# A change to a kernel

A Trainium2 kernel in raw Bass. Each change is traced through the code before it is run; then its result is given, and at the end why.

## The inputs

From the reference program:

~~~python
kernel_name = 'mk_hybrid_d2_jaxref_r8_23c0ad'
~~~

The reference program's inputs, by name, type and shape:

~~~text
L0_attn_a_x: float32 [16, 256, 128]
L0_attn_a_Wq: float32 [128, 1024]
L0_attn_a_Wk: float32 [128, 1024]
L0_attn_a_Wv: float32 [128, 1024]
L0_attn_a_Wo: float32 [1024, 128]
L0_attn_a_bo: float32 [128]
L0_attn_b_W_kqv: float32 [128, 384]
L0_attn_b_m: float32 [16, 1, 1]
L0_ffn_gate_w: float32 [128, 8]
L0_ffn_w1: float32 [8, 128, 512]
L0_ffn_w2: float32 [8, 512, 128]
L1_attn_a_Wqa: float32 [128, 64]
L1_attn_a_Wqb: float32 [64, 128]
L1_attn_a_Wkva: float32 [128, 32]
L1_attn_a_Wkvb: float32 [32, 64]
L1_attn_a_Wout: float32 [128, 128]
L1_attn_a_bout: float32 [128]
L1_attn_b_Wa: float32 [128, 128]
L1_attn_b_Wx: float32 [128, 128]
L1_attn_b_ba: float32 [128]
L1_attn_b_bx: float32 [128]
L1_attn_b_Lam: float32 [128]
L1_ffn_g_info: float32 [12, 2, 128]
L1_ffn_W_qkv: float32 [128, 384]
L1_ffn_W_proj: float32 [128, 128]
L1_ffn_b_proj: float32 [128]
~~~

## The kernel

This version passes the check below. Parts that the changes do not touch are left out, as marked.

~~~python
from contextlib import ExitStack
import concourse.bass as bass
from concourse import mybir
F32 = mybir.dt.float32
BF16 = mybir.dt.bfloat16
I32 = mybir.dt.int32
ALU = mybir.AluOpType
ACT = mybir.ActivationFunctionType
AX = mybir.AxisListType
P = 128
NB = 16
S = 256
NT = S // P
TILES = NB * NT
C = 128
H = 16
EPS = 1e-5
BIG = 1e30
D8 = C // H
# ... lines 20 to 23 left out
        self.sem, self.batch = sem, batch
        self.base, self.k, self.turn = 0, 0, None
    def add(self, n=1):
# ... lines 27 to 32 left out
        self.base, self.k, self.turn = self.base + self.k, 0, turn
    def leave(self, turns):
        assert self.k == 2 * self.batch, (self.sem, self.k, 2 * self.batch)
        self.base, self.k, self.turn = self.base + turns * self.k, 0, None
def wait(eng, sem, value):
    if isinstance(value, int) and value <= 0:
        return
    eng.wait_ge(sem, value)
def batches(eng, tallies, step, units=NB):
    step(-1, 1, True, False, False)
    step(0, 0, True, True, False)
    turns = (units - 2) // 2
# ... lines 45 to 53 left out
class Chain:
    def __init__(self, eng, sem, batch=0, settled=None):
        self.eng, self.t, self.settled = eng, Tally(sem, batch), settled
    def done(self, ins):
        ins.then_inc(self.t.sem, 1)
        self.eng.wait_ge(self.t.sem, self.t.add())
        if self.settled is not None:
            self.eng.sem_inc(self.settled, 1)
# ... lines 62 to 65 left out
def load(nc, K, loads):
    with ExitStack() as ctx:
# ... lines 68 to 70 left out
        own = nc.alloc_semaphore(name="pool_own")
# ... lines 72 to 76 left out
        turned = K.Mb[0][0:16].bitcast(BF16)
# ... lines 78 to 80 left out
        def _(sp):
            for n in range(parts):
                tiles = slice(n * TILES // parts, (n + 1) * TILES // parts)
# ... lines 84 to 140 left out
def norm_stats(K, s, split=False):
    me, ve, mo, vo = (K.moments[:, :, i] for i in (1, 2, 4, 5))
    def on_vector(dve):
        own = s["stat_dve"]
        dve.tensor_tensor(K.mean[:], me, mo, ALU.add).then_inc(own, 1)
        dve.tensor_tensor(K.spread[:], me, mo, ALU.subtract).then_inc(own, 1)
        dve.tensor_tensor(K.var[:], ve, vo, ALU.add).then_inc(own, 1)
        dve.wait_ge(own, 3)
        dve.tensor_scalar(K.mean[:], K.mean[:], 0.5, None, ALU.mult).then_inc(own, 1)
        dve.scalar_tensor_tensor(K.spread[:], K.spread[:], 0.25, K.spread[:], ALU.mult, ALU.mult).then_inc(own, 1)
        dve.tensor_scalar(K.var[:], K.var[:], 1.0 / C, EPS, ALU.mult, ALU.add).then_inc(own, 1)
        dve.wait_ge(own, 6)
        dve.tensor_tensor(K.var[:], K.var[:], K.spread[:], ALU.add).then_inc(s["var_ready"], 1)
        if not split:
            finish(dve)
    def finish(dve):
        own = s["stat_dve"]
        dve.wait_ge(s["rstd_ready"], 1)
        dve.reciprocal(K.rstd[:], K.rstd[:]).then_inc(own, 1)
        dve.wait_ge(own, 7)
        dve.scalar_tensor_tensor(K.shift[:], K.mean[:], -1.0, K.rstd[:], ALU.mult, ALU.mult).then_inc(s["norm_ready"], 1)
    def on_scalar(act):
        act.wait_ge(s["var_ready"], 1)
        act.activation(K.rstd[:], K.var[:], ACT.Sqrt).then_inc(s["rstd_ready"], 1)
    return ((on_vector, finish) if split else on_vector), on_scalar
# ... lines 166 to 170 left out
PAIRS = H // 2
# ... lines 172 to 228 left out
def narrow_attention(nc, K, kind, name, W):
# ... lines 230 to 233 left out
    REG, RH = K.REG, K.REG * H
# ... lines 235 to 239 left out
    with ExitStack() as ctx:
        ctx.enter_context(nc.cleanup_on_exit())
        def sb(n, shape, dt=F32):
            return ctx.enter_context(nc.sbuf_tensor(f"{name}_{n}", shape, dt))
# ... lines 244 to 253 left out
        shifted, spread = [s["shifted0"], s["shifted1"]], [s["spread0"], s["spread1"]]
        w = sb("w", [P, 4 if kind == "rope" else 2, C])
        xn = sb("xn", [P, 2, NT, C])
        xnt = sb("xnt", [P, 2, S])
# ... lines 258 to 278 left out
        if kind == "group":
# ... lines 280 to 282 left out
            negmax, sums, rsum = sb("negmax", [RH, 1]), sb("sums", [RH, 1]), sb("rsum", [RH, 1])
# ... lines 284 to 286 left out
        (stat_dve, finish_dve), stat_act = norm_stats(K, s, split=True)
        block = ctx.enter_context(nc.Block(name))
        fill, count = {}, [0, 0]
# ... lines 290 to 306 left out
        def _(sp):
# ... lines 308 to 323 left out
            for what, i, b in walk("sp"):
                par, turn = b % 2, b // 2
# ... lines 326 to 363 left out
        def _(pe):
# ... lines 365 to 384 left out
            for what, i, b in walk("pe"):
# ... lines 386 to 407 left out
                elif what == "max":
                    if i == 0:
                        if b == 0:
                            pe.wait_ge(s["rows"], ROWS_LANDED)
                            pe.wait_ge(s["weights"], 1)
                            wait(pe, s["set_act"], {"slope": 1, "group": 1, "rope": 2}[kind])
                        pe.wait_ge(landed[b % 2], LANDED * (b // 2 + 1))
                    wait(pe, s["maxed"], PAIRS * b + i)
# ... lines 416 to 431 left out
                elif what == "score":
                    if i == 0:
                        pe.wait_ge(spread[b % 2], 32 * (b // 2 + 1))
                    wait(pe, s["exps"], PAIRS * b + i)
# ... lines 436 to 450 left out
                elif what == "value":
                    if i == 0:
                        pe.wait_ge(drained[fill["v", b][0]], fill["v", b][1])
                    wait(pe, s["taken"], 2 * (b - 1) + i // 2 + 1)
# ... lines 455 to 471 left out
                elif what == "turnmax":
                    pe.wait_ge(s["split"], b + 1)
# ... lines 474 to 506 left out
        def _(act):
            stat_act(act)
            if kind == "slope":
                act.wait_ge(s["set_pe"], 1)
                act.activation(slope_rows[:], Tp[0:96, 0, :].bitcast(BF16)[:, 0:S], ACT.Copy).then_inc(s["set_act"], 1)
            if kind == "group":
                act.wait_ge(s["set_pe"], 1)
                act.activation(mask_rows[:], Tp[:, 0, :].bitcast(BF16)[:, 0:P], ACT.Copy).then_inc(s["set_act"], 1)
            if kind == "rope":
                act.wait_ge(s["set_pe"], 1)
                act.activation(wa[:], Tp[0:96, 0, 0:C], ACT.Copy).then_inc(s["set_act"], 1)
                act.wait_ge(s["set_pe"], 3)
                act.activation(angles[:].rearrange("p v s -> p (v s)"), Sp[:, 1, :], ACT.Copy).then_inc(s["set_act"], 1)
            act.wait_ge(s["norm_ready"], 1)
            for what, i, b in walk("act"):
                if what == "xn":
                    for t in range(NT):
                        tile = b * NT + t
                        ins = act.activation(xn[:, b % 2, t, :], K.X[:, tile, :], ACT.Identity, bias=K.shift[:, tile:tile + 1],
                                             scale=K.rstd[:, tile:tile + 1])
                    ins.then_inc(s["xn"], 1)
                elif what == "norm":
                    m, filling = fill["norm", b]
                    act.wait_ge(full[m], filling)
                    act.activation(xnt[:, b % 2, :], Mb[m][:, 0:S], ACT.Copy).then_inc(drained[m], 1)
                elif what == "qk":
                    m, filling = fill["qk", b]
                    act.wait_ge(full[m], filling)
                    wait(act, s["part"], 3 * (b - 1))
                    act.activation(qk[:, b % 2].rearrange("p a s -> p (a s)"), Mb[m][:], ACT.Copy).then_inc(drained[m], 1)
                elif what == "v":
                    m, filling = fill["v", b]
                    act.wait_ge(full[m], filling)
                    act.activation(va[:, b % KEEP, :, 0:HK, 0:D8],
                                   Mb[m][:, 0:NT * HK * D8].rearrange("p (t h d) -> p t h d", t=NT, d=D8), ACT.Copy).then_inc(drained[m], 1)
                elif what == "score":
                    act.wait_ge(s["scored"], PAIRS * b + i + 1)
                    wait(act, s["valued"], (PAIRS * b + i - AHEAD) // 2 + 1)
                    keys = S + P if causal else 2 * S
                    act.activation(pr[:, i % AHEAD, :, 0:keys], Tp[:, :, 0:keys], ACT.Exp).then_inc(s["exps"], 1)
                elif what == "take":
                    act.wait_ge(s["valued"], QUADS * b + 2 * i + 2)
                    act.activation(ot[:, i, :], Ob[i][:], ACT.Copy).then_inc(s["taken"], 1)
                elif what == "attn":
# ... lines 551 to 556 left out
                    act.activation(att_t[:, b % 2, first:S], Mb[m][:, first:S], ACT.Copy).then_inc(drained[m], 1)
# ... lines 558 to 561 left out
                elif what == "reg_turn":
                    m, filling = fill["reg_turn", b]
                    act.wait_ge(full[m], filling)
                    act.activation(pxt[:], Mb[m][:, 0:NT * RH], ACT.Copy).then_inc(drained[m], 1)
        @block.vector
        def _(dve):
            own = Chain(dve, s["dve_own"])
            stat_dve(dve)
            if kind == "slope":
# ... lines 571 to 574 left out
                ins.then_inc(s["weights"], 1)
            if kind == "group":
                for z, at in enumerate((W["q_at"], W["k_at"])):
                    dve.tensor_copy(w[:, z, :].rearrange("p (d z j) -> p d z j", d=D8, z=2),
                                    W["qk"][:, at:at + C].rearrange("p (j z d) -> p d z j", z=2, d=D8)).then_inc(s["dve_own"], 1)
                    own.t.add()
                own.done(dve.tensor_reduce(own16[:], K.ident[:].rearrange("p (d h) -> p h d", d=D8), AX.X, ALU.add))
                dve.tensor_copy(own_perm[:].rearrange("p (j z q) -> p z j q", z=2, q=REG),
                                own16[:].rearrange("p (z j) -> p z j", z=2).unsqueeze(3).to_broadcast([P, 2, PAIRS, REG])
                                ).then_inc(s["weights"], 1)
            if kind == "rope":
# ... lines 586 to 597 left out
                dve.tensor_copy(wv[:], Sp[:, 0, 32:64]).then_inc(s["weights"], 1)
            finish_dve(dve)
            def moments_of(b):
                for t in range(NT):
                    tile = b * NT + t
                    dve.bn_stats(K.moments[:, tile, :], K.X[:, tile, :]).then_inc(s["stats"], 1)
            for what, i, b in walk("dve"):
# ... lines 605 to 609 left out
                if what == "max":
                    dve.wait_ge(s["maxima"], PAIRS * b + i + 1)
                    if i == 0:
                        wait(dve, s["split"], b - 1)
# ... lines 614 to 619 left out
                elif what == "qk":
                    if b == 0:
                        dve.wait_ge(s["set_act"], 2)
                    wait(dve, s["summed"], b)
                    dve.tensor_tensor(by_cos[:], bank[:].rearrange("p (a s) -> p a s", a=2),
                                      angles[:, 0, :].unsqueeze(1).to_broadcast([P, 2, S]), ALU.mult).then_inc(drained[m], 1)
                elif what == "swapped":
                    dve.tensor_tensor(by_sin[:], bank[:].rearrange("p (a s) -> p a s", a=2),
                                      angles[:, 1, :].unsqueeze(1).to_broadcast([P, 2, S]), ALU.mult).then_inc(drained[m], 1)
                elif what == "turnmax":
                    wait(dve, shifted[b % 2], 16 * (b // 2))
                    dve.tensor_copy(rows[:, b % 2, :], bank[0:48].bitcast(BF16)[:, 0:S]).then_inc(drained[m], 1)
                elif what in ("turn0", "turn1"):
# ... lines 633 to 635 left out
                    dve.tensor_tensor(att[:, b % 2, :, 64 * k:64 * k + 64].rearrange("p t (h d) -> p t h d", d=D8), o[:, :, :, 0:D8],
                                      rc[:, k].unsqueeze(3).to_broadcast([P, NT, H // 2, D8]), ALU.mult).then_inc(drained[m], 1)
# ... lines 638 to 643 left out
                elif what == "attn" and kind == "group":
                    dve.wait_ge(s["reg_own"], 4 * b + 4)
                    dve.scalar_tensor_tensor(att_t[:, b % 2, 0:REG], bank[:, 0:REG], 0.5, reg[:, b % KEEP, :],
                                             ALU.mult, ALU.add).then_inc(s["reg_out"], 1)
                elif what == "project":
                    dve.wait_ge(s["biased"], b + 1)
                    x = K.X[:, NT * b:NT * b + NT, :]
# ... lines 651 to 653 left out
                elif what == "reg_scores":
                    dve.tensor_reduce(negmax[:], bank[0:RH, 0:S], AX.X, ALU.max, negate=True).then_inc(s["reg_own"], 1)
                elif what == "reg_sums":
                    dve.wait_ge(drained[fill["reg_scores", b][0]], fill["reg_scores", b][1])
                    dve.tensor_reduce(sums[:], px[:], AX.X, ALU.add).then_inc(s["reg_own"], 1)
                    dve.wait_ge(s["reg_own"], 4 * b + 2)
                    dve.reciprocal(rsum[:], sums[:]).then_inc(s["reg_own"], 1)
                    dve.wait_ge(s["reg_own"], 4 * b + 3)
                    dve.tensor_scalar(pxn[:], px[:], rsum[:], 0.5, ALU.mult, ALU.mult).then_inc(s["reg_probs"], 1)
                elif what == "reg_value":
                    dve.tensor_tensor(rblk[:], bank[:, 0:RH], K.own_head[:], ALU.mult).then_inc(drained[m], 1)
                    dve.wait_ge(drained[m], filling)
                    dve.tensor_reduce(reg[:, b % KEEP, :], rblk[:].rearrange("p (h q) -> p q h", q=REG), AX.X,
                                      ALU.add).then_inc(s["reg_own"], 1)
            dve.wait_ge(s["stats"], TILES)
        @block.gpsimd
        def _(pool):
            own = Chain(pool, s["pool_own"])
            if kind == "slope":
                m = K.slopes[:].rearrange("p (j z) -> p z j", z=2).unsqueeze(1).to_broadcast([P, NT, 2, PAIRS])
                pos = K.position[:].unsqueeze(2).unsqueeze(2).to_broadcast([P, NT, 2, PAIRS])
                for row in (0, 3):
                    own.done(pool.tensor_copy(slope[:], m))
                    if row == 3:
                        own.done(pool.tensor_tensor(slope[:], slope[:], pos, ALU.mult))
                        own.done(pool.tensor_scalar(slope[:], slope[:], -1.0, None, ALU.mult))
# ... lines 680 to 687 left out
            if kind == "rope":
                for v, table in enumerate((K.cos, K.sin)):
                    for z in range(2):
                        ins = pool.tensor_copy(angle_cols[:, :, v, 4 * z:4 * z + 4, :],
                                               table[:, :, 80 * z + 64:80 * z + 68].unsqueeze(3).to_broadcast([P, NT, 4, H]))
# ... lines 693 to 695 left out
            for what, i, b in walk("pool"):
                if what == "split":
# ... lines 698 to 702 left out
                        pool.wait_ge(drained[fill["turnmax", b - 2][0]], fill["turnmax", b - 2][1])
                    low = mx[:, b % 2, :, 0:NT, :]
                    to = [cols[:, b % 2, :, j].rearrange("p t z j -> p z t j") for j in range(3)]
                    own.done(pool.tensor_copy(to[0], low))
                    own.done(pool.tensor_tensor(mrest[:], low, to[0], ALU.subtract))
                    own.done(pool.tensor_copy(to[1], mrest[:]))
                    pool.tensor_tensor(to[2], mrest[:], to[1], ALU.subtract).then_inc(s["split"], 1)
                elif what == "parts":
                    if kind == "rope":
                        pool.wait_ge(drained[fill["swapped", b][0]], fill["swapped", b][1])
                        pool.wait_ge(drained[fill["qk", b][0]], fill["qk", b][1])
                        pool.tensor_tensor(qk[:, b % 2], by_cos[:], by_sin[:], ALU.add).then_inc(s["summed"], 1)
                        pool.wait_ge(s["summed"], b + 1)
                    else:
                        pool.wait_ge(drained[fill["qk", b][0]], fill["qk", b][1])
                    wait(pool, parted[b % 2], 96 * (b // 2))
                    pool.tensor_copy(parts[:, b % 2, 0], qk[:, b % 2]).then_inc(s["part"], 1)
                    pool.wait_ge(s["part"], 3 * b + 1)
                    own.done(pool.tensor_tensor(rest[:], qk[:, b % 2], parts[:, b % 2, 0], ALU.subtract))
                    pool.tensor_copy(parts[:, b % 2, 1], rest[:]).then_inc(s["part"], 1)
                    pool.wait_ge(s["part"], 3 * b + 2)
                    pool.tensor_tensor(parts[:, b % 2, 2], rest[:], parts[:, b % 2, 1], ALU.subtract).then_inc(s["part"], 1)
                elif what == "reg_v":
                    pool.wait_ge(drained[fill["v", b][0]], fill["v", b][1])
                    pool.tensor_copy(vplain[:].rearrange("p t (h d) -> p t h d", d=D8), va[:, b % KEEP, :, :, 0:D8]).then_inc(s["reg_v"], 1)
                elif what == "reg_q":
                    if b == 0:
                        pool.wait_ge(s["weights"], 1)
                    pool.tensor_tensor(qblk[:, b % 2].rearrange("p (h q) -> p h q", q=REG),
                                       qk[:, b % 2, 0, 0:REG].unsqueeze(1).to_broadcast([P, H, REG]),
                                       own_perm[:].rearrange("p (h q) -> p h q", q=REG), ALU.mult).then_inc(s["reg_q"], 1)
                elif what == "bias":
                    pool.wait_ge(s["xn"], b + 1)
                    x = K.X[:, NT * b:NT * b + NT, :]
                    pool.tensor_tensor(x, x, W["bias"].unsqueeze(1).to_broadcast([P, NT, C]), ALU.add).then_inc(s["biased"], 1)
def groups(nc, K, name, W):
    REG = K.REG
    with ExitStack() as ctx:
        ctx.enter_context(nc.cleanup_on_exit())
# ... lines 742 to 855 stand in the diff
            but_registers(first_q[:], first[:], 1.0)
            but_registers(first_k[:], first[:], 0.0)
# ... lines 858 to 900 stand in the diff
            dve.wait_ge(s["mm"], 1)
            own.done(dve.tensor_reduce(two[:], banks[4][0:2, 0:P], AX.X, ALU.max))
            dve.tensor_scalar(diag[:], K.ident[0:2, 0:2], two[:], None, ALU.mult).then_inc(s["spread"], 1)
            dve.wait_ge(s["all"], 1)
            own.done(dve.tensor_copy(both[:], banks[5][:, 0:2]))
            own.done(dve.tensor_tensor(span[:], both[:, 0:1], both[:, 1:2], ALU.add))
            own.done(dve.reciprocal(span[:], span[:]))
            own.done(dve.tensor_scalar(sim[:], sim[:], both[:, 0:1], span[:], ALU.add, ALU.mult))
            own.done(dve.tensor_scalar(first[:], sim[:], 0.9, None, ALU.is_gt))
            dve.tensor_scalar(second[:], first[:], -1.0, 1.0, ALU.mult, ALU.add).then_inc(s["pos"], 1)
            dve.wait_ge(s["pos"], 3)
            own.done(dve.tensor_scalar(K.mask[:, 0, :], first_q[:], -BIG, None, ALU.mult))
            own.done(dve.tensor_scalar(K.mask[:, 1, :], first_q[:], BIG, -BIG, ALU.mult, ALU.add))
            own.done(dve.tensor_copy(K.mask[:, 2, :], second_k[:]))
            own.done(dve.tensor_copy(K.mask[:, 3, :], first_k[:]))
E8 = 8
CAP = 2 * S // E8
HID = 512
HC = HID // P
def route(nc, K, name, W):
    with ExitStack() as ctx:
        ctx.enter_context(nc.cleanup_on_exit())
        def sb(n, shape, dt=F32):
            return ctx.enter_context(nc.sbuf_tensor(f"{name}_r_{n}", shape, dt))
        s = {n: nc.alloc_semaphore(name=f"{name}_r_{n}") for n in (
            "stat_dve", "var_ready", "rstd_ready", "norm_ready", "xn", "turned", "xnt", "logits", "copied",
            "less_max", "exps", "probs", "by_expert", "own", "slots", "by_token")}
        xn, xnt = sb("xn", [P, 2, NT, C]), sb("xnt", [P, 2, S])
        logit = sb("logit", [P, NT, NB, E8])
        greatest, total, inv = sb("greatest", [P, NT * NB]), sb("total", [P, NT * NB]), sb("inv", [P, NT * NB])
        work = [sb("work0", [P, S]), sb("work1", [P, S])]
        top, taken, place = sb("top", [P, 8]), sb("taken", [P, S]), sb("place", [P, S])
        zeros = sb("zeros", [P, S])
        stat_dve, stat_act = norm_stats(K, s)
        block = ctx.enter_context(nc.Block(name + "_r"))
        banks = K.banks
        turns = NB // 2
        @block.scalar
        def _(act):
            stat_act(act)
            act.wait_ge(s["norm_ready"], 1)
            def normed(n, par):
                for t in range(NT):
                    tile = bass.ds(n * NT + t, 1)
                    ins = act.activation(xn[:, par, t, :], K.X[:, tile, :].rearrange("p a c -> p (a c)"), ACT.Identity,
                                         bias=K.shift[:, tile], scale=K.rstd[:, tile])
                ins.then_inc(s["xn"], 1)
            def batch(n, par, count, more=True):
                act.wait_ge(s["turned"], count)
                act.activation(xnt[:, par, :], banks[par][:, 0:S], ACT.Copy).then_inc(s["xnt"], 1)
                if more:
                    normed(n + 2, par)
            normed(0, 0)
            normed(1, 1)
            with act.Fori(0, turns - 1) as i:
                batch(i * 2, 0, i * 2 + 1)
                batch(i * 2 + 1, 1, i * 2 + 2)
            batch(NB - 2, 0, NB - 1, False)
            batch(NB - 1, 1, NB, False)
# ... lines 960 to 962 left out
        def _(pe):
            def turn(par, count):
                pe.wait_ge(s["xn"], count)
                wait(pe, s["xnt"], count - 2)
                for t in range(NT):
                    ins = pe.transpose(banks[par][:, t * P:(t + 1) * P], xn[:, par, t, :], K.ident[:])
                ins.then_inc(s["turned"], 1)
            def batch(par, count, more=True):
                if more:
                    turn(1 - par, count + 1)
                pe.wait_ge(s["xnt"], count)
                wait(pe, s["copied"], count - 2)
                for t in range(NT):
                    ins = pe.matmul(banks[2 + par][:, t * E8:(t + 1) * E8], xnt[:, par, t * P:(t + 1) * P], W["gate"],
                                    start=True, stop=True)
                ins.then_inc(s["logits"], 1)
            turn(0, 1)
            batch(0, 1)
            batch(1, 2)
            with pe.Fori(1, turns - 1) as i:
                batch(0, i * 2 + 1)
                batch(1, i * 2 + 2)
            batch(0, NB - 1)
            batch(1, NB, False)
            pe.wait_ge(s["probs"], 1)
            for t in range(NT):
                ins = pe.transpose(banks[4][:, t * P:(t + 1) * P], K.prob[:, t].rearrange("p b e -> p (b e)"), K.ident[:])
            ins.then_inc(s["by_expert"], 1)
            pe.wait_ge(s["slots"], 1)
            for t in range(NT):
                ins = pe.transpose(banks[5][:, t * P:(t + 1) * P], place[:, t * P:(t + 1) * P], K.ident[:])
            ins.then_inc(s["by_token"], 1)
        @block.vector
        def _(dve):
            stat_dve(dve)
            def batch(n, par, count):
                dve.wait_ge(s["logits"], count)
                dve.tensor_copy(logit[:, :, bass.ds(n, 1), :], banks[2 + par][:, 0:NT * E8].rearrange(
                    "p (t a e) -> p t a e", a=1, e=E8)).then_inc(s["copied"], 1)
# ... lines 1002 to 1009 left out
            dve.wait_ge(s["copied"], NB)
# ... lines 1011 to 1017 left out
            dve.tensor_tensor(prob, prob, inv[:].unsqueeze(2).to_broadcast([P, NT * NB, E8]), ALU.mult).then_inc(s["probs"], 1)
# ... lines 1019 to 1048 left out
def experts(nc, K, name, W):
    U = 2
    UNITS = NB // U
    with ExitStack() as outer:
        outer.enter_context(nc.cleanup_on_exit())
        K.prob = outer.enter_context(nc.sbuf_tensor(f"{name}_prob", [P, NT, NB, E8], F32))
        K.slot = outer.enter_context(nc.sbuf_tensor(f"{name}_slot", [P, NT, NB, E8], F32))
        route(nc, K, name, W)
        ctx = outer
        def sb(n, shape, dt=F32):
            return ctx.enter_context(nc.sbuf_tensor(f"{name}_{n}", shape, dt))
# ... lines 1060 to 1064 left out
        xn = sb("xn", [P, 2, U, NT, C])
# ... lines 1066 to 1071 left out
        count_i, count = sb("count_i", [P, CAP], I32), sb("count", [P, CAP])
# ... lines 1073 to 1082 left out
        def _(pe):
# ... lines 1084 to 1087 left out
            def step(n, par, do_a, do_b, do_e):
                nxt = 1 - par
                for what, i in expert_schedule(do_a, do_b, do_e):
                    b, filling = bank_of(fill, what, i)
                    if b is not None:
                        bank = Mb[b]
                        wait(pe, drained[b], fill[b].value(1))
# ... lines 1095 to 1109 left out
                    elif what == "up":
# ... lines 1111 to 1113 left out
                        wait(pe, s["gelu"], up_t.add() - 2)
# ... lines 1115 to 1118 left out
                    elif what == "down":
                        if i % 4 == 0:
                            wait(pe, s["kept"], down_t.add() - 2)
# ... lines 1122 to 1137 left out
        def _(act):
# ... lines 1139 to 1141 left out
            def step(n, par, do_a, do_b, do_e):
                nxt = 1 - par
                for what, i in expert_schedule(do_a, do_b, do_e):
# ... lines 1145 to 1151 left out
                    elif what == "gather":
                        act.wait_ge(full[b], filling)
                        act.activation(xi[:, nxt, :, i, :], Mb[b][:].rearrange("p (e l) -> p e l", l=CAP),
                                       ACT.Copy).then_inc(drained[b], 1)
                    elif what == "up":
                        act.wait_ge(s["up"], up_t.add())
                        wait(act, s["down"], down_t.add() - 2)
# ... lines 1159 to 1161 left out
        def _(dve):
# ... lines 1163 to 1165 left out
            def step(n, par, do_a, do_b, do_e):
                nxt = 1 - par
                for what, i in expert_schedule(do_a, do_b, do_e):
# ... lines 1169 to 1184 left out
                    elif what == "add":
# ... lines 1186 to 1191 left out
                        for k in range(U * NT):
                            tile = bass.ds((n - 1) * U * NT + k, 1)
                            dve.bn_stats(K.moments[:, tile, :].rearrange("p a m -> p (a m)"),
                                         K.X[:, tile, :].rearrange("p a c -> p (a c)")).then_inc(s["stats"], 1)
# ... lines 1196 to 1200 left out
        def _(pool):
# ... lines 1202 to 1205 left out
            def step(n, par, do_a, do_b, do_e):
                nxt = 1 - par
                for what, i in expert_schedule(do_a, do_b, do_e):
                    if what == "onehot":
                        for u in range(U):
                            for t in range(NT):
                                pool.wait_ge(s["onehot"], onehot_t.add())
                                prob = K.prob[:, t, bass.ds((n + 1) * U + u, 1), :].rearrange("p a e -> p (a e)")
                                pool.tensor_tensor(gp[:, nxt, t, :, u, :], g[:, nxt, t, :, u, :],
                                                   prob.unsqueeze(2).to_broadcast([P, E8, CAP]), ALU.mult).then_inc(s["weighed"], 1)
            batches(pool, [onehot_t], step, UNITS)
def recurrent(nc, K, name, W):
    with ExitStack() as ctx:
        ctx.enter_context(nc.cleanup_on_exit())
        def sb(n, shape, dt=F32):
            return ctx.enter_context(nc.sbuf_tensor(f"{name}_{n}", shape, dt))
# ... lines 1222 to 1224 left out
        xn, xnt = sb("xn", [P, 2, NT, C]), sb("xnt", [P, 2, S])
        r, i_gate = sb("r", [P, NB, S]), sb("i_gate", [P, 2, S])
        ix, a, root = sb("ix", [P, NB, S]), sb("a", [P, NB, S]), sb("root", [P, NB, S])
# ... lines 1228 to 1230 left out
        stat_dve, stat_act = norm_stats(K, s)
        block = ctx.enter_context(nc.Block(name))
        banks = K.banks
        turns = NB // 2
        @block.scalar
        def _(act):
            act.wait_ge(s["lam"], 1)
            act.activation(soft[:, 0:1], lam[:, 0:1], ACT.Exp, scale=-1.0).then_inc(s["rate_own"], 1)
# ... lines 1239 to 1244 left out
            def normed(n, par):
                for t in range(NT):
                    tile = bass.ds(n * NT + t, 1)
                    ins = act.activation(xn[:, par, t, :], K.X[:, tile, :].rearrange("p a c -> p (a c)"), ACT.Identity,
                                         bias=K.shift[:, tile], scale=K.rstd[:, tile])
                ins.then_inc(s["xn"], 1)
            def batch(n, par, count, more=True):
                act.wait_ge(s["turned"], count)
                wait(act, s["inputs"], count - 2)
                act.activation(xnt[:, par, :], banks[par][:, 0:S], ACT.Copy).then_inc(s["xnt"], 1)
                if more:
                    normed(n + 2, par)
                act.wait_ge(s["gates"], count)
                act.activation(r[:, bass.ds(n, 1), :].rearrange("p a s -> p (a s)"), banks[2 + par][:, 0:S], ACT.Sigmoid, bias=W["ba"])
                act.activation(i_gate[:, par, :], banks[2 + par][:, S:2 * S], ACT.Sigmoid, bias=W["bx"]).then_inc(s["gated"], 1)
# ... lines 1260 to 1276 left out
        def _(pe):
# ... lines 1278 to 1280 left out
            def turn(par, count):
                pe.wait_ge(s["xn"], count)
                wait(pe, s["xnt"], count - 2)
                for t in range(NT):
                    ins = pe.transpose(banks[par][:, t * P:(t + 1) * P], xn[:, par, t, :], K.ident[:])
                ins.then_inc(s["turned"], 1)
            def batch(par, count, more=True):
                if more:
                    turn(1 - par, count + 1)
                pe.wait_ge(s["xnt"], count)
                wait(pe, s["gated"], count - 2)
                for w in range(2):
                    ins = pe.matmul(banks[2 + par][:, w * S:(w + 1) * S], wt[:, w, :], xnt[:, par, :], start=True, stop=True)
                ins.then_inc(s["gates"], 1)
# ... lines 1295 to 1314 left out
            dve.tensor_scalar(lam[:, 1:2], lam[:, 2:3], 0.0, None, ALU.max).then_inc(s["own"], 1)
# ... lines 1316 to 1319 left out
            dve.tensor_tensor(rate[:], lam[:, 1:2], soft[:, 1:2], ALU.add).then_inc(s["own"], 1)
            dve.wait_ge(s["own"], 3)
            dve.tensor_scalar(rate[:], rate[:], -8.0, None, ALU.mult).then_inc(s["rate"], 1)
            def batch(n, par, count):
                dve.wait_ge(s["gated"], count)
                dve.tensor_tensor(ix[:, bass.ds(n, 1), :].rearrange("p a s -> p (a s)"), i_gate[:, par, :], xnt[:, par, :],
                                  ALU.mult).then_inc(s["inputs"], 1)
# ... lines 1327 to 1379 left out
def wide_attention(nc, K, name, W):
    fills = [sum(b == m for banks in WIDE_BANK.values() for b in banks) for m in range(2)]
    with ExitStack() as ctx:
        ctx.enter_context(nc.cleanup_on_exit())
        def sb(n, shape, dt=F32):
            return ctx.enter_context(nc.sbuf_tensor(f"{name}_{n}", shape, dt))
# ... lines 1386 to 1390 left out
        xn, xnt = sb("xn", [P, 2, NT, C]), sb("xnt", [P, 2, S])
# ... lines 1392 to 1403 left out
        stat_dve, stat_act = norm_stats(K, s)
# ... lines 1405 to 1627 left out
def program(nc, A, out):
    K = Kept()
    K.REG = 5
    ctx = ExitStack()
    with ctx:
        def sb(n, shape, dt=F32):
            return ctx.enter_context(nc.sbuf_tensor(n, shape, dt))
        K.X = sb("x", [P, TILES, C])
        K.moments = sb("moments", [P, TILES, 6])
        K.mean, K.spread, K.var = sb("mean", [P, TILES]), sb("spread", [P, TILES]), sb("var", [P, TILES])
        K.rstd, K.shift = sb("rstd", [P, TILES]), sb("shift", [P, TILES])
        K.ident, K.ident16 = sb("ident", [P, P]), sb("ident16", [P, P], BF16)
        K.choose = sb("choose", [P, 192], BF16)
        K.corner_qk, K.corner_kq = sb("corner_qk", [P, 64], BF16), sb("corner_kq", [P, 64], BF16)
        K.position_i, K.position = sb("position_i", [P, NT], I32), sb("position", [P, NT])
        K.own_head = sb("own_head", [P, K.REG * H])
        K.not_first = sb("not_first", [64, K.REG * H], BF16)
        K.mask = sb("mask", [P, 4, TILES], BF16)
        K.va = sb("va", [P, KEEP, NT, H, 32])
        K.Sp, K.Tp = (ctx.enter_context(nc.psum_tensor(n, [P, 2, 512], F32)) for n in ("maxima", "scores"))
        banks = [K.Sp[:, 0, :], K.Sp[:, 1, :], K.Tp[:, 0, :], K.Tp[:, 1, :]]
        banks += [ctx.enter_context(nc.psum_tensor(f"bank{n}", [P, 512], F32)) for n in range(4, 8)]
        K.rows_dram = nc.dram_tensor("rows_dram", [16, S], BF16).ap()
        K.slope_dram = nc.dram_tensor("slope_dram", [6, 2, PAIRS, S], BF16).ap()
        K.mask_dram = nc.dram_tensor("mask_dram", [4, TILES, P], BF16).ap()
        K.shift_dram = nc.dram_tensor("shift_dram", [2, 3, 2, PAIRS, S], BF16).ap()
        K.stack_dram = nc.dram_tensor("stack_dram", [2, 2, PARTS, D8, 2, PAIRS, S], BF16).ap()
        K.Sb, K.Tb, K.Ob, K.Mb = banks[0:2], banks[2:4], banks[4:6], banks[6:8]
        K.banks = banks
        K.x_in = A["L0_attn_a_x"].rearrange("b (t p) c -> p (b t) c", p=P)
# ... lines 1658 to 1664 left out
        K.slopes = row("slopes", A["L0_attn_b_m"].rearrange("h a b -> (h a b)"), H)
# ... lines 1666 to 1673 left out
        K.cos, K.sin = weight("cos", [P, NT, 160], A["cos"]), weight("sin", [P, NT, 160], A["sin"])
# ... lines 1675 to 1680 left out
        K.guide = row("guide", A["L1_ffn_g_info"][0, 0, :], C)
# ... lines 1682 to 1721 left out
def kernel(**inputs):
# ... lines 1723 to 1732 left out
    inv = (1.0 / 10000.0 ** (np.arange(0, D8, 2, dtype=np.float32) / D8)).astype(np.float32)
    angle = np.outer(np.arange(S, dtype=np.float32), inv).astype(np.float32)
    scale = np.repeat(np.float32([D8 ** -0.5, 1.0]), [H, 4])
# ... lines 1736 to 1746 left out
~~~

## The check

Each version is built for the chip and then run in the instruction-level simulator with its race detector on. The run must end, and the outputs must be finite and agree with the reference within bounds. A version can fail by a data race, a semaphore race, a deadlock, NaN or inf, wrong values, a read of memory that it has not written, or a refusal by the build. The simulator fills memory that was never written with NaN and refuses most reads of bytes that still belong to an earlier tile.

## Change 1, to the kernel above

~~~diff
--- before.py
+++ after.py
@@ -742,114 +742,87 @@
         def sb(n, shape, dt=F32):
             return ctx.enter_context(nc.sbuf_tensor(f"{name}_g_{n}", shape, dt))
         s = {n: nc.alloc_semaphore(name=f"{name}_g_{n}") for n in (
-            "stat_dve", "var_ready", "rstd_ready", "norm_ready", "xn", "turned", "xnt", "q_full", "q_read",
-            "squared", "summed", "sums", "blocks", "own", "guided", "inv", "pool_own", "ends", "mm", "two", "spread", "all",
-            "pos", "ready", "scaled")}
+            "stat_dve", "var_ready", "rstd_ready", "norm_ready", "xn", "turned", "xnt", "q_full", "squared", "summed",
+            "dots", "inverted", "g_squared", "g_summed", "g_root", "own", "weights", "root", "sim", "ends", "mm", "spread", "all",
+            "pos", "scaled")}
         xn = sb("xn", [P, 2, NT, C])
         xnt = sb("xnt", [P, 2, S])
-        q = sb("q", [P, 2, S])
         square = sb("square", [P, 2, S])
-        own_block, guide_block, g_column = sb("own_block", [P, H]), sb("guide_block", [P, H]), sb("g_column", [P, 1])
-        g_sq, g_sum, g_inv, g_half = sb("g_sq", [P, C]), sb("g_sum", [P, H]), sb("g_inv", [P, H]), sb("g_half", [P, H])
-        guide = sb("guide", [P, C])
-        dots_squares, inv = sb("dots_squares", [P, TILES, 2, H]), sb("inv", [P, TILES, H])
-        dots, squares = dots_squares[:, :, 0, :], dots_squares[:, :, 1, :]
+        w = sb("w", [P, C + H])
+        g_sq, g_sum, g_norm = sb("g_sq", [P, C]), sb("g_sum", [P, H]), sb("g_norm", [P, H])
+        g_dot = sb("g_dot", [P, H])
+        squares, dots, inv = sb("squares", [P, 2, NT, H]), sb("dots", [P, TILES, H]), sb("inv", [P, TILES, H])
         sim, low, top = sb("sim", [P, TILES]), sb("low", [P, TILES]), sb("top", [P, TILES])
         ends, two, diag, ones = sb("ends", [P, 2]), sb("two", [2, 1]), sb("diag", [2, 2]), sb("ones", [2, P])
         both, span, first = sb("both", [P, 2]), sb("span", [P, 1]), sb("first", [P, TILES])
         first_q, first_k, second_k, second = sb("first_q", [P, TILES]), sb("first_k", [P, TILES]), sb("second_k", [P, TILES]), sb("second", [P, TILES])
-        stat_dve, stat_act = norm_stats(K, s)
+        (stat_dve, stat_finish), stat_act = norm_stats(K, s, split=True)
         block = ctx.enter_context(nc.Block(name + "_g"))
         banks = K.banks
-        turns = NB // 2
+        def queries(n):
+            return banks[2 + n % 2][:, 0:NT * (C + H)].rearrange("p (t c) -> p t c", t=NT)
         @block.scalar
         def _(act):
             stat_act(act)
+            act.wait_ge(s["g_summed"], 1)
+            act.activation(g_norm[:], g_sum[:], ACT.Sqrt).then_inc(s["g_root"], 1)
             act.wait_ge(s["norm_ready"], 1)
-            def normed(n, par):
+            def normed(n):
+                wait(act, s["turned"], n - 1)
                 for t in range(NT):
-                    tile = bass.ds(n * NT + t, 1)
-                    ins = act.activation(xn[:, par, t, :], K.X[:, tile, :].rearrange("p a c -> p (a c)"), ACT.Identity,
+                    tile = slice(n * NT + t, n * NT + t + 1)
+                    ins = act.activation(xn[:, n % 2, t, :], K.X[:, n * NT + t, :], ACT.Identity,
                                          bias=K.shift[:, tile], scale=K.rstd[:, tile])
                 ins.then_inc(s["xn"], 1)
-            def batch(n, par, count, more=True):
-                act.wait_ge(s["turned"], count)
-                act.activation(xnt[:, par, :], banks[par][:, 0:S], ACT.Copy).then_inc(s["xnt"], 1)
-                if more:
-                    normed(n + 2, par)
-                act.wait_ge(s["q_full"], count)
-                wait(act, s["summed"], count - 2)
-                act.activation(q[:, par, :], banks[2 + par][:, 0:S], ACT.Copy).then_inc(s["q_read"], 1)
-            normed(0, 0)
-            normed(1, 1)
-            batch(0, 0, 1)
-            batch(1, 1, 2)
-            with act.Fori(1, turns - 1) as i:
-                batch(i * 2, 0, i * 2 + 1)
-                batch(i * 2 + 1, 1, i * 2 + 2)
-            batch(NB - 2, 0, NB - 1, False)
-            batch(NB - 1, 1, NB, False)
-            act.wait_ge(s["sums"], NB)
-            act.activation(inv[:], squares, ACT.Sqrt).then_inc(s["inv"], 1)
+            for n in range(2):
+                normed(n)
+            for n in range(NB):
+                if n + 2 < NB:
+                    normed(n + 2)
+                wait(act, s["summed"], n - 1)
+                act.wait_ge(s["q_full"], n + 1)
+                act.activation(square[:, n % 2, :].rearrange("p (t c) -> p t c", t=NT), queries(n)[:, :, 0:C],
+                               ACT.Square).then_inc(s["squared"], 1)
+            act.wait_ge(s["inverted"], NB)
+            act.activation(inv[:], inv[:], ACT.Sqrt).then_inc(s["root"], 1)
         @block.tensor
         def _(pe):
-            pe.wait_ge(s["scaled"], 1)
-            def turn(par, count):
-                pe.wait_ge(s["xn"], count)
-                wait(pe, s["xnt"], count - 2)
+            def turn(n):
+                pe.wait_ge(s["xn"], n + 1)
+                wait(pe, s["xnt"], n - 1)
                 for t in range(NT):
-                    ins = pe.transpose(banks[par][:, t * P:(t + 1) * P], xn[:, par, t, :], K.ident[:])
+                    ins = pe.transpose(banks[n % 2][:, t * P:(t + 1) * P], xn[:, n % 2, t, :], K.ident[:])
                 ins.then_inc(s["turned"], 1)
-            def batch(par, count, more=True):
-                if more:
-                    turn(1 - par, count + 1)
-                pe.wait_ge(s["xnt"], count)
-                wait(pe, s["q_read"], count - 2)
-                pe.matmul(banks[2 + par][:, 0:S], W["q"], xnt[:, par, :], start=True, stop=True).then_inc(s["q_full"], 1)
-            def head_sums(par, count):
-                wait(pe, s["sums"], count - 2)
-                pe.wait_ge(s["squared"], count)
+            def query(n):
+                pe.wait_ge(s["xnt"], n + 1)
+                if n == 0:
+                    pe.wait_ge(s["weights"], 2)
+                wait(pe, s["squared"], n - 1)
+                wait(pe, s["dots"], n - 1)
                 for t in range(NT):
-                    tokens = slice(t * P, (t + 1) * P)
-                    pe.matmul(banks[4 + par][:, 2 * t * H:(2 * t + 1) * H], q[:, par, tokens], guide_block[:], start=True, stop=True)
-                    ins = pe.matmul(banks[4 + par][:, (2 * t + 1) * H:(2 * t + 2) * H], square[:, par, tokens], own_block[:],
-                                    start=True, stop=True)
-                ins.then_inc(s["summed"], 1)
-            turn(0, 1)
-            batch(0, 1)
-            batch(1, 2)
-            pe.wait_ge(s["blocks"], 1)
-            head_sums(0, 1)
-            with pe.Fori(1, turns - 1) as i:
-                batch(0, i * 2 + 1)
-                head_sums(1, i * 2)
-                batch(1, i * 2 + 2)
-                head_sums(0, i * 2 + 1)
-            batch(0, NB - 1)
-            head_sums(1, NB - 2)
-            batch(1, NB, False)
-            head_sums(0, NB - 1)
-            head_sums(1, NB)
+                    ins = pe.matmul(queries(n)[:, t, :], xnt[:, n % 2, t * P:(t + 1) * P], w[:], start=True, stop=True)
+                ins.then_inc(s["q_full"], 1)
+            turn(0)
+            for n in range(NB):
+                if n + 1 < NB:
+                    turn(n + 1)
+                query(n)
             pe.wait_ge(s["ends"], 2)
             pe.transpose(banks[4][0:2, 0:P], ends[:], K.ident[:]).then_inc(s["mm"], 1)
             pe.wait_ge(s["spread"], 1)
             pe.matmul(banks[5][:, 0:2], ones[:], diag[:], start=True, stop=True).then_inc(s["all"], 1)
         @block.gpsimd
         def _(pool):
-            own = Chain(pool, s["pool_own"])
-            own.done(pool.memset(g_half[:], -0.5))
-            own.done(pool.memset(ones[:], 1.0))
-            own.done(pool.tensor_tensor(g_sq[:], K.guide[:], K.guide[:], ALU.mult))
-            pool.wait_ge(s["guided"], 1)
-            own.done(pool.tensor_tensor(g_inv[:], g_sum[:], g_half[:], ALU.pow))
-            own.done(pool.tensor_tensor(guide[:].rearrange("p (h d) -> p h d", d=D8),
-                                        K.guide[:].rearrange("p (h d) -> p h d", d=D8),
-                                        g_inv[:].unsqueeze(2).to_broadcast([P, H, D8]), ALU.mult))
+            pool.tensor_tensor(g_sq[:], K.guide[:], K.guide[:], ALU.mult).then_inc(s["g_squared"], 1)
+            pool.memset(ones[:], 1.0)
+            if "scale" in W:
+                pool.wait_ge(s["scaled"], 1)
+            pool.tensor_copy(w[:, 0:C], W["q"]).then_inc(s["weights"], 1)
             def but_registers(dst, src, fill):
                 return pool.affine_select(out=dst.rearrange("p (b t) -> p b t", t=NT), in_=src.rearrange("p (b t) -> p b t", t=NT),
                                           compare_op=ALU.is_ge, fill=fill, base=-REG, pattern=[[0, NB], [P, NT]],
                                           channel_multiplier=1)
-            pool.wait_ge(s["inv"], 2)
+            pool.wait_ge(s["sim"], 1)
             but_registers(low[:], sim[:], BIG)
             but_registers(top[:], sim[:], -BIG).then_inc(s["pos"], 1)
             pool.wait_ge(s["pos"], 2)
@@ -858,43 +831,44 @@
             but_registers(second_k[:], second[:], 0.0).then_inc(s["pos"], 1)
         @block.vector
         def _(dve):
+            own = Chain(dve, s["own"])
             stat_dve(dve)
+            dve.wait_ge(s["g_squared"], 1)
+            dve.tensor_reduce(g_sum[:], g_sq[:].rearrange("p (h d) -> p h d", d=D8), AX.X, ALU.add).then_inc(s["g_summed"], 1)
+            stat_finish(dve)
             if "scale" in W:
-                dve.wait_ge(s["norm_ready"], 1)
                 dve.tensor_scalar(W["scale"][0], W["scale"][0], W["scale"][1], None, ALU.mult).then_inc(s["scaled"], 1)
-            else:
-                dve.memset(sim[:], 0.0).then_inc(s["scaled"], 1)
-            dve.wait_ge(s["pool_own"], 3)
-            dve.tensor_reduce(g_sum[:], g_sq[:].rearrange("p (h d) -> p h d", d=D8), AX.X, ALU.add).then_inc(s["guided"], 1)
-            own = Chain(dve, s["own"])
-            own.done(dve.tensor_copy(own_block[:], K.own_head[:].rearrange("p (h q) -> p h q", q=REG)[:, :, 0]))
-            dve.wait_ge(s["pool_own"], 5)
-            own.done(dve.tensor_tensor(g_sq[:], guide[:], K.ident[:], ALU.mult))
-            own.done(dve.tensor_reduce(g_column[:], g_sq[:], AX.X, ALU.add))
-            dve.tensor_scalar(guide_block[:], own_block[:], g_column[:], None, ALU.mult).then_inc(s["blocks"], 1)
-            def squares_of(par, count):
-                dve.wait_ge(s["q_read"], count)
-                wait(dve, s["summed"], count - 2)
-                dve.tensor_tensor(square[:, par, :], q[:, par, :], q[:, par, :], ALU.mult).then_inc(s["squared"], 1)
-            def keep(n, par, count):
-                dve.wait_ge(s["summed"], count)
-                dve.tensor_copy(dots_squares[:, bass.ds(n * NT, NT)],
-                                banks[4 + par][:, 0:NT * 2 * H].rearrange("p (t z h) -> p t z h", t=NT, z=2)).then_inc(s["sums"], 1)
-            squares_of(0, 1)
-            squares_of(1, 2)
-            keep(0, 0, 1)
-            with dve.Fori(1, turns) as i:
-                squares_of(0, i * 2 + 1)
-                keep(i * 2 - 1, 1, i * 2)
-                squares_of(1, i * 2 + 2)
-                keep(i * 2, 0, i * 2 + 1)
-            keep(NB - 1, 1, NB)
-            dve.wait_ge(s["inv"], 1)
-            dve.wait_ge(s["sums"], NB)
-            own.done(dve.reciprocal(inv[:], inv[:]))
-            own.done(dve.tensor_tensor(dots, dots, inv[:], ALU.mult))
-            own.done(dve.tensor_reduce(sim[:], dots, AX.X, ALU.add))
-            dve.tensor_scalar(sim[:], sim[:], 1.0 / H, None, ALU.mult).then_inc(s["inv"], 1)
+                dve.wait_ge(s["scaled"], 1)
+            dve.wait_ge(s["g_summed"], 1)
+            own.done(dve.tensor_tensor(g_sq[:], W["q"], K.guide[:], ALU.mult))
+            own.done(dve.tensor_reduce(g_dot[:], g_sq[:].rearrange("p (h d) -> p h d", d=D8), AX.X, ALU.add))
+            dve.wait_ge(s["g_root"], 1)
+            own.done(dve.reciprocal(g_norm[:], g_norm[:]))
+            dve.tensor_tensor(w[:, C:C + H], g_dot[:], g_norm[:], ALU.mult).then_inc(s["weights"], 1)
+            def take(n):
+                dve.wait_ge(s["turned"], n + 1)
+                wait(dve, s["q_full"], n - 1)
+                dve.tensor_copy(xnt[:, n % 2, :], banks[n % 2][:, 0:S]).then_inc(s["xnt"], 1)
+            def sums(n):
+                tiles = slice(n * NT, n * NT + NT)
+                dve.wait_ge(s["squared"], n + 1)
+                dve.tensor_copy(dots[:, tiles, :], queries(n)[:, :, C:C + H]).then_inc(s["dots"], 1)
+                wait(dve, s["inverted"], n - 1)
+                dve.tensor_reduce(squares[:, n % 2].rearrange("p t h -> p (t h)"),
+                                  square[:, n % 2, :].rearrange("p (h d) -> p h d", d=D8), AX.X, ALU.add).then_inc(s["summed"], 1)
+                dve.wait_ge(s["summed"], n + 1)
+                dve.reciprocal(inv[:, tiles, :], squares[:, n % 2]).then_inc(s["inverted"], 1)
+            take(0)
+            for n in range(NB):
+                if n + 1 < NB:
+                    take(n + 1)
+                sums(n)
+            dve.wait_ge(s["dots"], NB)
+            dve.wait_ge(s["root"], 1)
+            own.done(dve.tensor_tensor(dots[:], dots[:], inv[:], ALU.mult))
+            own.done(dve.tensor_reduce(sim[:], dots[:], AX.X, ALU.add))
+            dve.tensor_scalar(sim[:], sim[:], 1.0 / H, None, ALU.mult).then_inc(s["sim"], 1)
+            dve.wait_ge(s["sim"], 1)
             dve.wait_ge(s["pos"], 1)
             dve.tensor_reduce(ends[:, 0:1], low[:], AX.X, ALU.min, negate=True).then_inc(s["ends"], 1)
             dve.tensor_reduce(ends[:, 1:2], top[:], AX.X, ALU.max).then_inc(s["ends"], 1)
~~~

### Trace

1. The diff, in its order.
 - Semaphores: `q_read`, `sums`, `blocks`, `guided`, `inv`, `pool_own`, `two`, `ready` go. `dots`, `inverted`, `g_squared`, `g_summed`, `g_root`, `weights`, `root`, `sim` come. The count stays 25.
 - Buffers: `q`, `own_block`, `guide_block`, `g_column`, `g_inv`, `g_half`, `guide`, `dots_squares` go. `w` [P,144], `g_norm`, `g_dot`, `squares` [P,2,2,16] and a separate `dots` come.
 - `norm_stats` is now split, and `queries(n)` views columns 0:288 of bank 2+n%2.
 - ACT: adds the Sqrt of `g_sum`, unrolls `normed`, squares straight from PSUM, and ends with Sqrt of `inv`.
 - PE: `turn` and `query`, unrolled; `head_sums` goes.
 - Pool: `g_sq`, `ones`, a copy into `w`; the waits change.
 - DVE: guide weights, `take`, `sums`, and the final similarity.

2. Names and space. Do the untouched lines still use a deleted name? The tail uses `own`, `two`, `diag`, `both`, `span`, `sim`, and semaphores `mm`, `spread`, `all`, `pos`; all exist, `two` as a buffer. Pool's `own` is gone and no remaining Pool line uses it. Per partition, 2048 (`q`) and 4096 bytes (`dots_squares`) leave, while 576, 256 and 2048 bytes are the main arrivals, so usage shrinks.

3. Start-up order, looking for a cycle. ACT does `stat_act` (waits `var_ready`), then waits `g_summed` 1. DVE's `on_vector` increments `var_ready`, then waits `g_squared` 1, which is Pool's first instruction. DVE then increments `g_summed` and enters `stat_finish`, waiting `rstd_ready` 1; ACT issued that Sqrt before its `g_summed` wait. `finish` waits `own` 7 on `stat_dve`: six earlier increments plus the reciprocal make 7. ACT's `norm_ready` wait follows. No cycle.

4. Guide buffers. `g_sq` is written by Pool and read by DVE after `g_squared`. DVE overwrites it with `dve.tensor_tensor(g_sq[:], W["q"], K.guide[:], ALU.mult)` only after `dve.wait_ge(s["g_summed"], 1)`, which is the completion of that read. `g_norm` is written by ACT and inverted by DVE after `g_root` 1; `own.done` stands before the read into `w[:, C:C + H]`.

5. Weight scaling. Could Pool copy `W["q"]` before it is scaled? Under `"scale" in W` both Pool and DVE wait `scaled` 1, incremented by the scaling instruction. Without the key nobody waits. The dropped `norm_ready` wait guarded shift and rstd, which the scaling line does not name. PE no longer waits `scaled`, but it now reads `w` and not `W["q"]`, after `weights` 2. `weights` has exactly one increment from Pool and one from DVE, so 2 means both: no ambiguity.

6. `ones` has lost its own wait. `pool.memset(ones[:], 1.0)` carries no increment, yet PE reads it in the last matmul. The Trainium skill's PSUM page calls the GpSimd queue strict FIFO; its GPSIMD page warns that one core may begin the next instruction before the others finish. The later `tensor_copy` increments `weights` only when all eight cores have completed it, and each core takes its share after its own share of the memset. Waiting on `weights` 2 therefore covers `ones`, across partitions as well. `ones` sits on two partitions, both in core 0's range.

7. Arithmetic of the reformulation. Old: q[m,s] = sum over c of W[c,m]·x[c,s], dotted per head with the guide. New: stationary `xnt` tokens [128,128], moving `w` [128,144], so output [token, 144]. Columns 0:128 are q; columns 128:144 are x·(sum over d of W·guide)/|guide|, which equals the per-head dot product by linearity. Every partition needs the guide row, which `row` is taken to put there; the old `guide*K.ident` diagonal took only element p of `guide` on partition p. Heads are `(h d)` in both guide uses; the old `g_sum` grouped the guide channels that way. `inv` = sqrt(1/squares), as 1/sqrt before. Mean over H is kept.

8. Shapes. `queries(n)` is 2·144 = 288 fp32 columns, within the 512 of a bank. `square` [P,256] regrouped by d=8 gives 32 groups, ordered t then h, matching `squares[:, n % 2]` flattened. `dots[:, tiles, :]` and `queries(n)[:, :, C:C + H]` are both [P,2,16]. The `sim` reduction is [P,32,16] to [P,32]. Both matmuls of a batch use `start=True` in one bank; the second clears written bits but not data (the Trainium skill, PSUM page), and neither accumulates.

9. First trips. `normed(0)`, `normed(1)` make `xn` 2. PE `turn(0)` needs `xn` 1, `turn(1)` needs `xn` 2 and `xnt` 0. DVE `take(0)` needs `turned` 1 and makes `xnt` 1. `query(0)` needs `xnt` 1 and `weights` 2, makes `q_full` 1. ACT n=0: `normed(2)` needs `turned` 1, then `q_full` 1, `squared` 1. DVE `take(1)` needs `turned` 2; `sums(0)` needs `squared` 1. All are reachable.

10. Middle trip, n=5. ACT: `normed(7)` waits `turned` 6; `summed` 4; `q_full` 6. PE: `turn(6)` waits `xn` 7 and `xnt` 5; `query(5)` waits `xnt` 6, `squared` 4, `dots` 4. DVE: `take(6)` waits `turned` 7, `q_full` 5; `sums(5)` waits `squared` 6, `inverted` 4. `xn` 7 came from ACT trip 4, `turned` 7 from PE's own trip 5 before `query(5)`, so no wait points forward in a circle. Last trip n=15: no `normed`, `turn` or `take`; `query(15)` needs `xnt` 16 from `take(15)`, issued at DVE trip 14. `squared`, `dots`, `inverted` end at 16 = NB.

11. Reuse of slots of parity n%2. `xn`: overwritten after `turned` n-1, batch n-2 transposed. Banks 0/1: after `xnt` n-1, batch n-2 copied. `xnt`: after `q_full` n-1. Banks 2/3: after both `squared` n-1 and `dots` n-1. `square`: after `summed` n-1. `squares`: after `inverted` n-1. Each counts the reader of batch n-2 exactly.

12. A bank conflict between ACT and DVE on bank 2+n%2 is the sharper question, since both read one batch. DVE reads only after `dve.wait_ge(s["squared"], n + 1)`, when ACT has finished. ACT returns to that bank for n+2 after `q_full` n+3, which `query(n+2)` issues only after `dots` n+1. They are serial.

13. Finish. ACT waits `inverted` 16, takes Sqrt of `inv` in place, increments `root`. DVE waits `dots` 16 and `root` 1, then chains through `own.done`. Pool reads `sim` after `sim` 1, the scaling by `1.0 / H`. `pos` still gets 1 from `top`, 2 from `second`, 3 from `second_k`. Banks 4 and 5 are now used only by the tail. The removed `memset` of `sim` is not needed: the reduce writes all of it first.

14. Rounding near `ALU.is_gt` 0.9 could flip a token, since sums are associated differently; at fp32 the shift is tiny, so this is a small risk. No race, cycle, unwritten read or illegal operand was found. The riskiest new access is the shared read of banks 2 and 3, closed by `dve.wait_ge(s["squared"], n + 1)` with PE's `wait(pe, s["dots"], n - 1)`. The forecast is a pass.

Verdict before the run: it passes the check (chance of passing: 90 in 100).

### Result

The version passed the check. It also gave the right result on a Trainium2 chip.

## Why change 1 passed

A near version failed with a data race:

~~~text
PsumBankConflict: PSUM bank conflict (core 0): Activation READ(scores) and the earlier DVE READ(scores) both use PSUM bank 2, partitions 0-31, and nothing orders them: the earlier instruction is DVE instruction #1799 and engine Activation is only synchronized with DVE instructions through #1797.
Prior Instruction I-17704 : DVE TensorCopy wait:S[l5_group_g_q_full]>=1 out=[dt.float32@l5_group_g_dots_set:[[512, 128], [1, 32]]] in=[dt.float32@scores_set+128:[[1024, 128], [144, 2], [1, 16]]]  update:S[l5_group_g_dots]++1
[cut]
~~~

From that version to this one:

~~~diff
--- before.py
+++ after.py
@@ -852,7 +852,6 @@
             def sums(n):
                 tiles = slice(n * NT, n * NT + NT)
-                dve.wait_ge(s["q_full"], n + 1)
+                dve.wait_ge(s["squared"], n + 1)
                 dve.tensor_copy(dots[:, tiles, :], queries(n)[:, :, C:C + H]).then_inc(s["dots"], 1)
-                dve.wait_ge(s["squared"], n + 1)
                 wait(dve, s["inverted"], n - 1)
                 dve.tensor_reduce(squares[:, n % 2].rearrange("p t h -> p (t h)"),
~~~

The riskiest place is the pair of engines reading one PSUM bank. For batch n, ACT squares `queries(n)[:, :, 0:C]` and DVE copies `queries(n)[:, :, C:C + H]`, both from bank 2+n%2. The columns are disjoint, but the PSUM page states that ScalarE-read against VectorE-read on one bank and quadrant collides even at disjoint columns. That skill-page rule decides the case, and the checker's message applies it too.

The line that keeps it right is `dve.wait_ge(s["squared"], n + 1)` before the copy, so ACT's read is finished first. The other direction is closed by PE's `wait(pe, s["dots"], n - 1)`: the bank's next `q_full`, on which ACT waits, follows DVE's copy.

The near version waited only for `q_full` before the copy and for `squared` after it. ACT also starts on `q_full`, so nothing ordered the two reads. The message names them: the DVE TensorCopy waiting `l5_group_g_q_full` >= 1 (batch 0) into `dots`, and the Activation READ of `scores`, both on bank 2, partitions 0-31. The diff only moves the `squared` wait up into the place of the `q_full` wait, which it drops. The PSUM page reports the same pairing raising the error on trn2; no chip run of the near version is shown.

The trace in hindsight. Step 12 decided it: it asked about ACT and DVE sharing the bank and found both orderings, `squared` n+1 and `dots` n+1. Recounted: 25 semaphores before and after, 288 columns, and the n=5 wait values all stand. Steps 5 and 7 lean partly on left-out lines, namely what `W["scale"]` holds and how `row` fills `K.guide`. The pass settles step 14's doubt about `ALU.is_gt` 0.9 for the tested inputs, in the simulator and in the chip run. Step 6's argument for `ones` rests on queue order and per-core order; the right result on the chip agrees with it but does not prove it.

To carry over. When a change lets ScalarE and VectorE both read one matmul result from PSUM, check that a semaphore orders the two reads by bank and quadrant in both directions, including the next refill, even if the columns are disjoint.
